# A change to a kernel

A Trainium2 kernel in raw Bass. Each change is traced through the code before it is run; then its result is given, and at the end why.

## The inputs

From the reference program:

~~~python
kernel_name = 'mk_perceiver_d1_seqx_r4_9be328'
~~~

The reference program's inputs, by name, type and shape:

~~~text
x: float32 [16, 64, 256]
ctx_1024: float32 [16, 1601, 256]
L0_xattn_Wq: float32 [256, 256]
L0_xattn_bq: float32 [256]
L0_xattn_Wk: float32 [256, 256]
L0_xattn_bk: float32 [256]
L0_xattn_Wv: float32 [256, 256]
L0_xattn_bv: float32 [256]
L0_xattn_Wo: float32 [256, 256]
L0_xattn_bo: float32 [256]
L0_attn_Wqkv: float32 [256, 768]
L0_attn_bqkv: float32 [768]
L0_attn_Wout: float32 [256, 256]
L0_attn_bout: float32 [256]
L0_ffn_wg: float32 [256, 8]
L0_ffn_W: float32 [8, 256, 256]
L0_ffn_b: float32 [8, 256]
~~~

## The kernel

This version passes the check below. Parts that the changes do not touch are left out, as marked.

~~~python
import numpy as np
import concourse.bass as bass
from concourse import mybir
from contextlib import ExitStack
P = 128
D = 256
KT = D // P
HEADS = 16
DH = D // HEADS
B = 16
SQ = 64
SK = 1601
NCH = -(-SK // P)
SKP = SK + SK % 2
LAST = SK - (NCH - 1) * P
HP = HEADS // 2
TILES = B * SQ // P
E = 8
CAP = B * SQ // E
EPS = 1e-5
VW = 66
OW = 65
NPAR = 4
NSB = 2
QSENT = 16 * 3 * 4
LANES = 2
ROUNDS = TILES // LANES
C_ID, C_TRI, C_MASK, C_J, C_DESC, C_ROPE = 0, 128, 256, 264, 266, 274
NCONST = C_ROPE + 2 * DH
NPIECE = -(-SK // 512)
KUNITS = KT * NPIECE
VUNITS = -(-NCH // 2)
NKV = KUNITS + VUNITS
FULL = SK // 512
MUNITS = 2 * (4 * FULL + 1)
NM = MUNITS + 2
KV_SLOTS = [[0, 1], [2, 3], [8, 9], [4, 5], [6], [10, 7], [], [11], [12], [13], [], [], [14]]
M_COUNT = [0, 0, 0, 3, 1, 2, 2, 4, 4, 3, 2, 2, 3]
M_SLOTS = [list(range(sum(M_COUNT[:k]), sum(M_COUNT[:k + 1]))) for k in range(NCH)]
PE_ORDER, PE_FIRST = '0mKm1mwWKm', 'K0RmmKm1wKWm'
DVE_ORDER, DVE_FIRST = 'mpammKmK', 'KmapmKKmm'
ACT_ORDER, ACT_FIRST = '0K1K', 'KR0K1K'
LOW_AT = [0, 0, 0, 4]
SHIFT_SLOT = 10
SHIFT_POS = [M_SLOTS[SHIFT_SLOT][0], NM - 1]
def max_unit(m):
    half, nth = divmod(m, 4 * FULL + 1)
    if nth < 4 * FULL:
        return [(0, 4 * half + nth // FULL, nth % FULL)]
    rest = SK - FULL * 512
    return [(j * rest, 4 * half + j, FULL) for j in range(4)]
def q_at(hp):
    return 2 * (hp % 4) + hp // 4
def front_pos(m):
    return m + (m >= SHIFT_POS[0])
KV_POS = {u: n for n, u in enumerate(u for slot in KV_SLOTS for u in slot)}
GPS_CHUNKS = [2, 4, 5, 6, 7, 8, 9, 10, 11, 12]
DVE_CHUNKS = [k for k in range(NCH) if k not in GPS_CHUNKS]
LAST_GPS = [0, 3, 6, 9]
LAST_DVE = [k for k in range(NCH) if k not in LAST_GPS]
def piece(n):
    return n * 512, min(512, SK - n * 512)
def keys_of(k):
    return k * P, (P if k < NCH - 1 else LAST)
ONES2 = float(np.array([0x3F803F80], np.uint32).view(np.float32)[0])
class Step:
    def __init__(self, i, u):
        self.i, self.u, self.par = i, u, u % 2
        self.front = i is not None or u < B
        self.attend = i is not None or 1 <= u <= B
        self.tail = i is not None or u >= 2
    def at(self, n, c):
        return n * self.u + c if self.i is None else self.i * (2 * n) + (n * self.u + c)
    def half(self, c):
        return self.u // 2 + c if self.i is None else self.i + (self.u // 2 + c)
def low_chunks(step, back):
    last = step.i is None and step.u - back == B - 1
    return (LAST_GPS, LAST_DVE) if last else (GPS_CHUNKS, DVE_CHUNKS)
def wait(eng, sem, step, n, c):
    if step.i is None and n * step.u + c <= 0:
        return
    assert n * step.u + c > 0
    eng.wait_ge(sem, step.at(n, c))
def run_steps(emit, last):
    for u in range(last):
        emit(Step(None, u))
def last_use(k, slots_now, slots_before):
    for j in range(k - 1, -1, -1):
        if slots_now[j] == slots_now[k]:
            return j
    n = len(slots_before)
    for j in range(n - 1, -1, -1):
        if slots_before[j] == slots_now[k]:
            return j - n
    raise ValueError(k)
S_BANK = [h % NSB for h in range(2 * NCH)]
P_SLOT = [[(k + par) % NPAR for k in range(NCH)] for par in range(2)]
S_PREV = [last_use(h, S_BANK, S_BANK) for h in range(2 * NCH)]
P_PREV = [[last_use(k, P_SLOT[par], P_SLOT[1 - par]) for k in range(NCH)] for par in range(2)]
def build(nc, x, ctxT, wqT, wkT, wvT, bqk, woT, wqkv, wout, brows, wg, weT, be, consts, ones2, out):
    f32, bf16 = mybir.dt.float32, mybir.dt.bfloat16
    ALU, ACT, AX = mybir.AluOpType, mybir.ActivationFunctionType, mybir.AxisListType
    ctx = ExitStack()
    with ctx:
        def sb(name, shape, dt=f32):
            return ctx.enter_context(nc.sbuf_tensor(name, shape, dt))
        def sem(name):
            return ctx.enter_context(nc.semaphore(name))
        cst = sb("cst", [P, NCONST])
        ident, tri = cst[:, C_ID:C_ID + P], cst[:, C_TRI:C_TRI + P]
        mask8, jmask = cst[:, C_MASK:C_MASK + 8], cst[:, C_J:C_J + 2]
# ... lines 112 to 114 left out
        half_neg = sb("half_neg", [P, TILES])
        x_all = sb("x_all", [P, TILES * D])
# ... lines 117 to 121 left out
        kstack = [sb(f"kstack{p}", [P, HP, SKP], bf16) for p in range(2)]
        vstack = [sb(f"vstack{p}", [P, NCH, HP, VW], bf16) for p in range(2)]
        qstack = [sb(f"qstack{p}", [P, HP, P], bf16) for p in range(2)]
        prob = [sb(f"prob{p}", [P, HP * P]) for p in range(NPAR)]
        plow = [sb(f"plow{p}", [P, HP * P], bf16) for p in range(NPAR)]
# ... lines 127 to 133 left out
        w_f = [att_all[:, n * KT * D:(n + 1) * KT * D].rearrange("p (k n) -> p k n", k=KT) for n in range(2)]
        w_hi = [sb(f"w_hi{n}", [P, KT, D], bf16) for n in range(2)]
        w_lo = [sb(f"w_lo{n}", [P, KT, D], bf16) for n in range(2)]
        bcol = sb("bcol", [P, 2, KT])
        bq4 = sb("bq4", [P, KT])
        wq_sb = prob[0][:, 0:KT * D].rearrange("p (k n) -> p k n", k=KT)
        h0 = prob[1][:, :].rearrange("p (t n) -> p t n", n=D)
        h0T = [cbuf[1][:, k, 0:B * SQ] for k in range(KT)]
        qT = [prob[2], prob[3]]
        qhi = [plow[0], plow[1]]
        qlo = [plow[2], plow[3]]
        qbd_hi = kstack[1][:, 0:4, :].rearrange("p a n -> p (a n)")[:, 0:B * 2 * P]\
            .rearrange("p (b t c) -> p b t c", b=B, t=KT)
        qbd_lo = kstack[1][:, 4:8, :].rearrange("p a n -> p (a n)")[:, 0:B * 2 * P]\
            .rearrange("p (b t c) -> p b t c", b=B, t=KT)
        q_dram = nc.dram_tensor("q_stacked", [B, 96, HP, P], bf16, kind="Internal").ap()
        st0 = sb("st0", [P, TILES, 6])
        mv0 = sb("mv0", [P, TILES, 2])
        ve0 = sb("ve0", [P, TILES])
        rs0 = sb("rs0", [P, TILES])
        wo_sb = sb("wo_sb", [P, KT, D])
        wqkv_sb = sb("wqkv_sb", [P, KT, 3 * D])
        wqkv_low = sb("wqkv_low", [P, KT, 3 * D], bf16)
        wout_sb = sb("wout_sb", [P, KT, D])
        wg_sb = sb("wg_sb", [P, KT, E])
        be_sb = sb("be_sb", [E, D])
        brow = sb("brow", [P, 6, D])
# ... lines 161 to 167 left out
        def carve(n):
            r = min(r for r in range(len(rooms)) if used[r] + n <= rooms[r].shape[1])
            used[r] += n
            return rooms[r][:, used[r] - n:used[r]]
# ... lines 172 to 184 left out
        def lane_tiles(name, shape):
            return [sb(f"{name}_{n}", shape) for n in lanes]
# ... lines 187 to 190 left out
        before = lane_tiles("before", [P, E])
# ... lines 192 to 194 left out
        ps_kv = ctx.enter_context(nc.psum_tensor("ps_kv", [P, 2, 512], f32))
        ps_front = ctx.enter_context(nc.psum_tensor("ps_front", [P, 2, 512], f32))
        ps_score = ctx.enter_context(nc.psum_tensor("ps_score", [P, NSB, 512], f32))
        ps_out = ctx.enter_context(nc.psum_tensor("ps_out", [P, 2, 512], f32))
        f_bank = [[pair[:, n, :] for n in range(2)] for pair in (ps_kv, ps_front)]
        b_bank = [[pair[:, n, :] for n in range(2)] for pair in (ps_score, ps_out)]
        ld_ones, qhi_rdy, qbd_hi_rdy = sem("ld_ones"), sem("qhi_rdy"), sem("qbd_hi_rdy")
        ld_x, ld_c, ld_w, ld_wq, ld_b, ld_t, ld_e = (
            sem(n) for n in ("ld_x", "ld_c", "ld_w", "ld_wq", "ld_b", "ld_t", "ld_e"))
        ones_set, chain0, ve0_rdy, rs0_rdy = (sem(n) for n in ("ones_set", "chain0", "ve0_rdy", "rs0_rdy"))
        fills_set = sem("fills_set")
        h0_rdy, h0T_ps, h0T_rdy, q_ps, qbd_lo_rdy, q_sent, w_rdy = (
            sem(n) for n in ("h0_rdy", "h0T_ps", "h0T_rdy", "q_ps", "qbd_lo_rdy", "q_sent", "w_rdy"))
        c_loaded = [sem("c_loaded0"), sem("c_loaded1")]
        q_loaded = sem("q_loaded")
# ... lines 210 to 233 left out
        def added(p, n):
            return p * E + n
        def values(eng, p, back=0):
            due = [p * LANES + (n + 1 - back * LANES) for n in lanes]
            return due if isinstance(p, int) else [eng.snap(value) for value in due]
        def rounds(eng, emit):
            emit(0, values(eng, 0), None)
            with eng.Fori(1, ROUNDS) as p:
                emit(p, values(eng, p), values(eng, p, 1))
            emit(ROUNDS, None, values(eng, ROUNDS, 1))
        block = ctx.enter_context(nc.Block())
        def high(a):
            return a.bitcast(bf16)[:, 1::2]
        def kv_bank(step, u):
            return ps_kv[:, (KV_POS[u] + NKV * step.par) % 2, :]
        def c_high(par, k, n0, n):
            return cbuf[par][:, k, :].bitcast(bf16)[:, 2 * n0 + 1:2 * (n0 + n):2]
        def p_high(slot, c0, n):
            return prob[slot][:, :].bitcast(bf16)[:, 2 * c0 + 1:2 * (c0 + n):2]
        @block.sync
        def _(sp):
            sp.dma_start(x_all[:, :].rearrange("p (t d) -> p t d", t=TILES),
                         x.rearrange("(t p) d -> p t d", p=P)).then_inc(ld_x, 16)
            sp.dma_start(wq_sb, wqT.rearrange("(k p) n -> p k n", p=P)).then_inc(ld_wq, 16)
            sp.dma_start(cbuf[0][:, :, :], ctxT[0].rearrange("(k p) n -> p k n", p=P)).then_inc(c_loaded[0], 16)
            def steps(step):
                par = step.par
                now, nxt = step.at(1, 0), step.at(1, 2)
                wait(sp, score_done, step, 2 * NCH, -2 * NCH)
                src = q_dram[bass.ds(now, 1)] if step.i is not None else q_dram[step.u:step.u + 1]
                sp.dma_start(qstack[par][0:96, :, :], src[0]).then_inc(q_loaded, 16)
                for t in range(KT):
                    wait(sp, kv_free, step, NKV, KV_POS[NPIECE * (t + 1) - 1] + 1)
                    for r in range(4):
                        for g, src in enumerate((khigh, klow, khigh)):
                            sp.dma_start(kstack[par][32 * g:32 * g + 32, 4 * t + r, 0:SK],
                                         src[32 * r:32 * r + 32, t, 0:SK]).then_inc(k_stacked[4 * t + r], 16)
                if step.i is not None or step.u + 2 < B:
                    wait(sp, kv_done, step, NKV, NKV)
                    src = ctxT[nxt] if step.i is None else ctxT[bass.ds(nxt, 1)][0]
                    sp.dma_start(cbuf[par][:, :, :], src.rearrange("(k p) n -> p k n", p=P))\
                        .then_inc(c_loaded[par], 16)
            sp.dma_start(kstack[0][96:98, :, :].rearrange("p a n -> p (a n)").bitcast(f32), ones2).then_inc(ld_ones, 16)
            sp.wait_ge(q_ps, 4)
            sp.dma_start(cbuf[1][:, :, :], ctxT[1].rearrange("(k p) n -> p k n", p=P)).then_inc(c_loaded[1], 16)
            sp.wait_ge(qbd_hi_rdy, 2)
            for g, parts in enumerate((qbd_hi, qbd_hi, qbd_lo)):
                if g == 2:
                    sp.wait_ge(qbd_lo_rdy, 2)
                for r in range(4):
                    sp.dma_start(q_dram[:, 32 * g:32 * g + 32, 2 * r:2 * r + 2, :].rearrange("b q t c -> q b (t c)"),
                                 parts[32 * r:32 * r + 32, :, :, :].rearrange("q b t c -> q b (t c)"))\
                        .then_inc(q_sent, 16)
            sp.wait_ge(q_sent, QSENT)
            sp.dma_start(kstack[1][96:98, :, :].rearrange("p a n -> p (a n)").bitcast(f32), ones2).then_inc(ld_ones, 16)
            run_steps(steps, B)
            sp.wait_ge(kv_done, NKV * B)
            for k in range(KT):
                sp.dma_start(we_sb[k].rearrange("p (e n) -> p e n", e=E),
                             weT.rearrange("e (k p) n -> k p e n", p=P)[k]).then_inc(ev["out"] if k else ld_e, 16)
            with sp.Fori(0, ROUNDS) as p:
                due = values(sp, p)
                for n in lanes:
                    row = sp.snap(p * (LANES * P) + n * P)
                    sp.wait_ge(ev["y"], due[n])
                    sp.wait_ge(ld_x, 16)
                    sp.dma_start(out[bass.ds(row, P), :], b_y[n]).then_inc(ev["out"], 16)
            sp.wait_ge(ev["out"], 16 * TILES + 16)
        @block.gpsimd
        def _(pool):
            nc.gpsimd.memset(ones_f[:, :], 1.0).then_inc(ones_set, 1)
            nc.gpsimd.memset(half_neg[:, :], -0.5).then_inc(ones_set, 1)
            pool.dma_start(cst[:, :], consts).then_inc(ld_c, 16)
            pool.dma_start(w_f[0][:, :, :], wkT.rearrange("(k p) n -> p k n", p=P)).then_inc(ld_w, 16)
            pool.dma_start(w_f[1][:, :, :], wvT.rearrange("(k p) n -> p k n", p=P)).then_inc(ld_w, 16)
            pool.dma_start(bcol[:, :, :], bqk).then_inc(ld_b, 16)
            pool.wait_ge(ones_set, 2)
            pool.wait_ge(ve0_rdy, 1)
            nc.gpsimd.tensor_tensor(rs0[:, :], ve0[:, :], half_neg[:, :], ALU.pow).then_inc(rs0_rdy, 1)
            pool.dma_start(wo_sb[:, :, :], woT.rearrange("(k p) n -> p k n", p=P)).then_inc(ld_t, 16)
            pool.dma_start(wqkv_sb[:, :, :], wqkv.rearrange("(k p) n -> p k n", p=P)).then_inc(ld_t, 16)
            pool.dma_start(wout_sb[:, :, :], wout.rearrange("(k p) n -> p k n", p=P)).then_inc(ld_t, 16)
            pool.dma_start(wg_sb[:, :, :], wg.rearrange("(k p) n -> p k n", p=P)).then_inc(ld_t, 16)
            pool.dma_start(be_sb[:, :], be).then_inc(ld_t, 16)
            pool.dma_start(brow[:, :, :].rearrange("p a n -> p (a n)"), brows.partition_broadcast(P)).then_inc(ld_t, 16)
            def low_context(par, quarter):
                k, (a, n) = quarter // 2, ((0, 801), (801, 800))[quarter % 2]
                nc.gpsimd.tensor_tensor(clow[par][:, k, a:a + n], cbuf[par][:, k, a:a + n], c_high(par, k, a, n),
                                        ALU.subtract).then_inc(clow_done, 1)
            pool.wait_ge(c_loaded[0], 16)
            for quarter in range(4):
                low_context(0, quarter)
            pool.wait_ge(ld_t, 16 * 6)
            for k in range(KT):
                nc.gpsimd.tensor_tensor(wqkv_low[:, k, :], wqkv_sb[:, k, :], high(wqkv_sb[:, k, :]), ALU.subtract)\
                    .then_inc(wqkv_rdy, 1)
            def steps(step):
                par = step.par
                if step.i is not None or step.u + 1 < B:
                    pool.wait_ge(c_loaded[1 - par], ctx_value(step))
                    wait(pool, kv_done, step, NKV, 0)
                    for quarter in range(4):
                        if LOW_AT[quarter] == 0 or not step.attend:
                            low_context(1 - par, quarter)
                if step.attend:
                    b = 1 - par
                    for nth, k in enumerate(low_chunks(step, 1)[0]):
                        if step.i is not None or step.u + 1 < B:
                            for quarter in range(4):
                                if nth and LOW_AT[quarter] == nth:
                                    low_context(1 - par, quarter)
                        _, n = keys_of(k)
                        slot = P_SLOT[b][k]
                        wait(pool, exp_done, step, 2 * NCH, 2 * k + 2 - 2 * NCH)
                        wait(pool, pv_done, step, NCH, P_PREV[b][k] + 1 - NCH)
                        nc.gpsimd.tensor_tensor(plow[slot][0:n, :], prob[slot][0:n, :], p_high(slot, 0, HP * P)[0:n],
                                                ALU.subtract).then_inc(plow_gps, 1)
            def ctx_value(step):
                loads = 16 * ((step.u + 1) // 2 + 1)
                return loads if step.i is None else step.i * 16 + loads
            run_steps(steps, B + 2)
            def inverse_roots(a, due):
                for n in lanes:
                    pool.wait_ge(ev["var" + a], due[n])
                    nc.gpsimd.tensor_tensor(rs[a][n][:, :], ve[a][n][:, :], half_neg[:, 0:1], ALU.pow)\
                        .then_inc(ev["rs" + a], 1)
            def low_rows(a, low, rows, high_rows, due):
                for n in lanes:
                    pool.wait_ge(ev[f"h{a}H"], due[n])
                    nc.gpsimd.tensor_tensor(flat3(low[n]), flat3(rows[n]), flat3(high_rows[n]), ALU.subtract)\
                        .then_inc(ev[f"h{a}L"], 1)
            def emit(p, front, back):
# ... lines 366 to 379 left out
                if front:
# ... lines 381 to 389 left out
                    for n in lanes:
                        pool.wait_ge(ev["x1"], front[n])
                        if back:
                            pool.wait_ge(ev["x2"], back[n])
                        nc.gpsimd.tensor_tensor(b_res[n], f_x[n], brow[:, 5, :], ALU.add).then_inc(ev["res"], 1)
            pool.wait_ge(att_done, 2 * B)
            rounds(pool, emit)
        @block.tensor
        def _(pe):
            pe.wait_ge(ld_c, 16)
            for t in range(TILES):
                pe.wait_ge(h0_rdy, t + 1)
                if t >= 2:
                    pe.wait_ge(h0T_rdy, t - 1)
                for k in range(KT):
                    mm = nc.tensor.transpose(ps_front[:, t % 2, k * P:(k + 1) * P],
                                             h0[:, t % 4, k * P:(k + 1) * P], ident)
                mm.then_inc(h0T_ps, 1)
            pe.wait_ge(ld_wq, 16)
            pe.wait_ge(h0T_rdy, TILES)
            for o in range(KT):
                for half in range(2):
                    for k, hT in enumerate(h0T):
                        mm = nc.tensor.matmul(ps_score[:, half, :] if o == 0 else ps_out[:, half, :],
                                              wq_sb[:, k, o * P:(o + 1) * P], hT[:, half * 512:half * 512 + 512],
                                              start=(k == 0), stop=(k == KT - 1))
                    mm.then_inc(q_ps, 1)
            pe.wait_ge(w_rdy, 4)
            def project(step, u):
                par = step.par
# ... lines 420 to 439 left out
            def max_scores(step, m):
                par = step.par
                ps = ps_front[:, front_pos(m) % 2, :]
                bank_free(step, front_pos(m))
                if m == 0:
                    wait(pe, q_loaded, step, 16, 16)
                for at, hp, n in max_unit(m):
                    n0, nn = piece(n)
                    if n == 0:
# ... lines 449 to 452 left out
            def bank_free(step, pos, back=0):
                pos, back = (pos - 2, back) if pos >= 2 else (pos - 2 + NM, back + 1)
                if pos in SHIFT_POS:
                    wait(pe, shift_copied, step, 2, SHIFT_POS.index(pos) + 1 - 2 * back)
                else:
                    wait(pe, m_free, step, MUNITS, pos - (pos > SHIFT_POS[0]) + 1 - MUNITS * back)
            def shift_rows(step, half, back):
                wait(pe, shift_ready, step, 2, half + 1 - 2 * back)
                bank_free(step, SHIFT_POS[half], back)
                for j in range(4):
                    mm = nc.tensor.matmul(ps_front[96:98, SHIFT_POS[half] % 2, j * P:(j + 1) * P],
                                          mparts[:, 4 * half + j, :], ident_bf[:, :], start=True, stop=True,
                                          tile_position=(0, 96))
                mm.then_inc(shift_done, 1)
# ... lines 467 to 501 left out
            def steps(step):
                def weigh_part(k, half):
                    if k >= 2 and step.attend:
                        weigh(step, k - 2, 1, half)
                    if k < 2 and step.tail:
                        weigh(step, NCH - 2 + k, 2, half)
                for k in range(NCH):
                    ms = list(M_SLOTS[k]) if step.front else []
                    kv = list(KV_SLOTS[k]) if step.front else []
                    if k == 0 and step.front:
                        pe.wait_ge(c_loaded[step.par], step.half(1) * 16)
                        wait(pe, clow_done, step, 4, 4)
                    if k == 0 and step.i is None and step.u == 1:
                        pe.wait_ge(fills_set, 2)
                        pe.wait_ge(ld_ones, 32)
                    if k == SHIFT_SLOT and step.front:
                        shift_rows(step, 0, 0)
                    for what in PE_FIRST if k == 0 else PE_ORDER:
                        if what == "m" and ms:
                            max_scores(step, ms.pop(0))
                        if what == "K" and kv:
                            project(step, kv.pop(0))
                        if what == "R" and step.attend:
                            shift_rows(step, 1, 1)
                        if what in "01" and step.attend:
                            score_half(step, 2 * k + int(what))
                        if what in "wW":
                            weigh_part(k, "wW".index(what))
            run_steps(steps, B + 2)
            def transposes(dst, src, need, done, value):
                pe.wait_ge(ev[need], value)
                for j in range(src.shape[1] // P):
                    mm = nc.tensor.transpose(dst[:, j * P:(j + 1) * P], src[:, j * P:(j + 1) * P], ident)
                mm.then_inc(ev[done], 1)
            def product(dst, lhsT, rhs, done):
                for k in range(KT):
                    mm = nc.tensor.matmul(dst, lhsT[:, k, :], rhs(k), start=(k == 0), stop=(k == KT - 1))
                mm.then_inc(done, 1)
            def product3(dst, rows_high, rows_low, w, w_low, done, low_event, value):
                for k in range(KT):
                    for part, rhs in enumerate((high(w(k)), w_low(k))):
                        nc.tensor.matmul(dst, rows_high[:, k, :], rhs, start=(k == 0 and part == 0), stop=False)
                pe.wait_ge(ev[low_event], value)
                for k in range(KT):
                    mm = nc.tensor.matmul(dst, rows_low[:, k, :], high(w(k)), start=False, stop=(k == KT - 1))
                mm.then_inc(done, 1)
            def experts(n, pair, value):
                if pair == 0:
                    pe.wait_ge(ev["h2H"], value)
                cols = slice(2 * pair * D, 2 * (pair + 1) * D)
                product3(b_bank[n][pair % 2], b_high[n], b_low[n], lambda k: we_sb[k][:, cols],
                         lambda k: we_low[k][:, cols], e_ps[pair], "h2L", value)
# ... lines 554 to 631 left out
            rounds(pe, emit)
        @block.scalar
        def _(act):
            for t in range(TILES):
                act.wait_ge(h0T_ps, t + 1)
                for k, hT in enumerate(h0T):
                    cp = nc.scalar.copy(hT[:, t * P:(t + 1) * P], ps_front[:, t % 2, k * P:(k + 1) * P])
                cp.then_inc(h0T_rdy, 1)
            act.wait_ge(qhi_rdy, 1)
            for o in range(KT):
                for j in range(2):
                    cp = nc.scalar.activation(qbd_hi[:, :, o, j * SQ:(j + 1) * SQ],
                                              qhi[o][:, :].rearrange("p (b q) -> p b q", b=B), ACT.Copy,
                                              scale=jmask[:, j:j + 1])
                cp.then_inc(qbd_hi_rdy, 1)
            def high_part(step, u):
                par = step.par
                wait(act, kv_done, step, NKV, KV_POS[u] + 1)
                if u < KUNITS:
                    t, n = divmod(u, NPIECE)
                    n0, nn = piece(n)
                    if n == 0:
                        for r in range(4):
                            wait(act, k_stacked[4 * t + r], step, 48, 0)
                    nc.scalar.activation(khigh[:, t, n0:n0 + nn], kv_bank(step, u)[:, 0:nn], ACT.Identity,
                                         bias=bcol[:, 1, t:t + 1]).then_inc(high_done, 1)
                else:
                    c0 = 2 * (u - KUNITS)
                    nch = min(2, NCH - c0)
                    rows = P if c0 + nch < NCH else LAST
                    if u == KUNITS:
                        wait(act, pv_done, step, NCH, -NCH)
                    nc.scalar.copy(vstack[par][0:rows, c0:c0 + nch, :, 0:32],
                                   kv_bank(step, u)[0:rows, 0:nch * D].rearrange("p (c h d) -> p c h d", c=nch, h=HP))\
                        .then_inc(high_done, 1)
            def exponentials(step, h):
                k, e = divmod(h, 2)
                b = 1 - step.par
                _, nn = keys_of(k)
                slot = P_SLOT[b][k]
                wait(act, score_done, step, 2 * NCH, h + 1 - 2 * NCH)
                if e == 0:
                    wait(act, pv_done, step, NCH, P_PREV[b][k] + 1 - NCH)
                nc.scalar.activation(prob[slot][0:nn, e * 512:e * 512 + 512], ps_score[0:nn, S_BANK[h], :], ACT.Exp)\
                    .then_inc(exp_done, 1)
            def copy_shift(step, half, back):
                wait(act, shift_done, step, 2, half + 1 - 2 * back)
                nc.scalar.copy(qstack[(step.par + back) % 2][96:98, half::2, :],
                               ps_front[96:98, SHIFT_POS[half] % 2, :].rearrange("p (h c) -> p h c", h=4))\
                    .then_inc(shift_copied, 1)
            def steps(step):
                for k in range(NCH):
                    kv = list(KV_SLOTS[k]) if step.front else []
                    if k == SHIFT_SLOT and step.front:
                        copy_shift(step, 0, 0)
                    if k == 2 and step.tail:
                        wait(act, pv_done, step, NCH, -NCH)
                        nc.scalar.copy(osb2[:, :, :], ps_out[:, :, 0:4 * OW]).then_inc(out_copied, 1)
                    for what in ACT_FIRST if k == 0 else ACT_ORDER:
                        if what == "K" and kv:
                            high_part(step, kv.pop(0))
                        if what == "R" and step.attend:
                            copy_shift(step, 1, 1)
                        if what in "01" and step.attend:
                            exponentials(step, 2 * k + int(what))
            run_steps(steps, B + 2)
            def evacuate(dst, src, need, done, value):
                act.wait_ge(ev[need], value)
                nc.scalar.copy(dst, src).then_inc(ev[done], 1)
            def transposed(rows, src, name, due, high_rows=None):
                for n in lanes:
                    evacuate(flat3(rows[n]), src[n][:, 0:D], name + "T_ps", name + "T", due[n])
                    if high_rows:
                        nc.scalar.copy(flat3(high_rows[n]), src[n][:, 0:D]).then_inc(ev[name + "H"], 1)
            def emit(p, front, back):
                if back:
# ... lines 708 to 728 left out
                for n in lanes if front else ():
                    for g in range(2):
                        act.wait_ge(ev[f"pT_ps{g}"], front[n])
                        cp = nc.scalar.copy(flat3(pT[n])[:, g * 512:(g + 1) * 512], f_bank[n][g])
                    cp.then_inc(ev["pT"], 1)
            rounds(act, emit)
        @block.vector
        def _(dve):
            count = [0]
            def link(ins):
                count[0] += 1
                ins.then_inc(chain0, 1)
                dve.wait_ge(chain0, count[0])
            for p in range(2):
                nc.vector.memset(vstack[p][:, :, :, 64:66], 1.0).then_inc(fills_set, 1)
            dve.wait_ge(ld_x, 16)
            for t in range(TILES):
                st = nc.vector.bn_stats(st0[:, t, :], x_all[:, t * D:(t + 1) * D])
            link(st)
            for t in range(TILES):
                ag = nc.vector.bn_aggr(mv0[:, t, :], st0[:, t, :])
            link(ag)
            nc.vector.tensor_scalar_add(ve0[:, :], mv0[:, :, 1], EPS).then_inc(ve0_rdy, 1)
            dve.wait_ge(ld_b, 16)
            nc.vector.tensor_scalar_mul(bq4[:, :], bcol[:, 0, :], DH ** -0.5)
            dve.wait_ge(ld_c, 16)
            nc.vector.tensor_copy(ident_bf[:, :], ident)
            dve.wait_ge(rs0_rdy, 1)
            for t in range(TILES):
                if t >= 4:
                    dve.wait_ge(h0T_ps, t - 3)
                nc.vector.tensor_scalar(h0[:, t % 4, :], x_all[:, t * D:(t + 1) * D], mv0[:, t, 0:1], rs0[:, t:t + 1],
                                        ALU.subtract, ALU.mult).then_inc(h0_rdy, 1)
            dve.wait_ge(ld_w, 32)
            for n in range(2):
                nc.vector.tensor_copy(w_hi[n][:, :, :], w_f[n][:, :, :]).then_inc(w_rdy, 1)
            dve.wait_ge(w_rdy, 2)
            for n in range(2):
                nc.vector.tensor_tensor(w_lo[n][:, :, :], w_f[n][:, :, :], w_hi[n][:, :, :], ALU.subtract)\
                    .then_inc(w_rdy, 1)
            for o in range(KT):
                for half in range(2):
                    dve.wait_ge(q_ps, 2 * o + half + 1)
                    last = nc.vector.tensor_scalar(
                        qT[o][:, half * 512:half * 512 + 512], ps_score[:, half, :] if o == 0 else ps_out[:, half, :],
                        DH ** -0.5, bq4[:, o:o + 1], ALU.mult, ALU.add)
            link(last)
            for o in range(KT):
                last = nc.vector.tensor_copy(qhi[o][:, :], qT[o][:, :])
            last.then_inc(qhi_rdy, 1)
            dve.wait_ge(qhi_rdy, 1)
            for o in range(KT):
                last = nc.vector.tensor_tensor(qlo[o][:, :], qT[o][:, :], qhi[o][:, :], ALU.subtract)
            link(last)
            for o in range(KT):
                for j in range(2):
                    last = nc.vector.tensor_scalar(qbd_lo[:, :, o, j * SQ:(j + 1) * SQ],
                                                   qlo[o][:, :].rearrange("p (b q) -> p b q", b=B),
                                                   jmask[:, j:j + 1], None, ALU.mult)
                last.then_inc(qbd_lo_rdy, 1)
            nc.vector.memset(before[0][:, :], 0.0).then_inc(ev["before"], 1)
            def low_prob(step, k):
                b = 1 - step.par
                _, nn = keys_of(k)
                slot = P_SLOT[b][k]
                wait(dve, exp_done, step, 2 * NCH, 2 * k + 2 - 2 * NCH)
                wait(dve, pv_done, step, NCH, P_PREV[b][k] + 1 - NCH)
                nc.vector.tensor_tensor(plow[slot][0:nn, :], prob[slot][0:nn, :], p_high(slot, 0, HP * P)[0:nn],
                                        ALU.subtract).then_inc(plow_dve, 1)
            def low_part(step, u):
                par = step.par
# ... lines 800 to 816 left out
            def maximum(step, m):
                wait(dve, m_done, step, MUNITS, m + 1)
                ps = ps_front[:, front_pos(m) % 2, :]
                unit = max_unit(m)
                _, hp, n = unit[0]
                _, nn = piece(n)
                nc.vector.reduce_max(maxes[:, hp:hp + len(unit), n],
                                     ps[:, 0:len(unit) * nn].rearrange("p (h k) -> p h k", k=nn), AX.X).then_inc(m_free, 1)
                if m % (MUNITS // 2) == MUNITS // 2 - 1:
                    shift(step, m // (MUNITS // 2))
# ... lines 827 to 851 left out
            def steps(step):
                for k in range(NCH):
                    ms = list(M_SLOTS[k]) if step.front else []
                    kv = list(KV_SLOTS[k]) if step.front else []
                    for what in DVE_FIRST if k == 0 else DVE_ORDER:
                        if what == "m" and ms:
                            maximum(step, ms.pop(0))
                        if what == "K" and kv:
                            low_part(step, kv.pop(0))
                        if what == "p" and step.attend and k >= 1 and k - 1 in low_chunks(step, 1)[1]:
                            low_prob(step, k - 1)
                        if what == "a" and k == 3 and step.tail:
                            attended(step)
                if step.attend and NCH - 1 in low_chunks(step, 1)[1]:
                    low_prob(step, NCH - 1)
            run_steps(steps, B + 2)
            def tt(out_, a, b, op, done, value, need=()):
                for name in need:
                    dve.wait_ge(ev[name], value)
                nc.vector.tensor_tensor(out_, a, b, op).then_inc(ev[done], 1)
            def moments(n, a, x_rows, value):
                dve.wait_ge(ev["x" + a], value)
                nc.vector.bn_stats(stats[a][n][:, :], x_rows).then_inc(ev["stats" + a], 1)
                dve.wait_ge(ev["stats" + a], value)
                nc.vector.tensor_copy(spare[n][:, :], x_rows[:, 0:1])
                nc.vector.bn_aggr(mv[a][n][:, :], stats[a][n][:, :]).then_inc(ev["agg" + a], 1)
                dve.wait_ge(ev["agg" + a], value)
                nc.vector.tensor_scalar_add(ve[a][n][:, :], mv[a][n][:, 1:2], EPS).then_inc(ev["var" + a], 1)
            def normalised(n, a, x_rows, dst, value):
                dve.wait_ge(ev["rs" + a], value)
                nc.vector.tensor_scalar(dst, x_rows, mv[a][n][:, 0:1], rs[a][n][:, :], ALU.subtract, ALU.mult)\
                    .then_inc(ev["h" + a], 1)
# ... lines 884 to 903 left out
            def count(n, due):
                tt(before[(n + 1) % LANES][:, :], before[n][:, :], mask[n][:, :], ALU.add, "before", due[n],
                   ("mask", "before"))
            def weights(n, due):
                dve.wait_ge(ev["ex"], due)
                nc.vector.reciprocal(gate[n][:, :], lsum[n][:, :]).then_inc(ev["gate"], 1)
                dve.wait_ge(ev["loc_ps"], due)
                nc.vector.scalar_tensor_tensor(keep[n][:, :], locations(n), float(CAP), mask[n][:, :], ALU.is_lt,
                                               ALU.mult).then_inc(ev["keep"], 1)
                dve.wait_ge(ev["keep"], due)
                dve.wait_ge(ev["gate"], due)
                nc.vector.tensor_scalar(wgt[n][:, :], keep[n][:, :], gate[n][:, :], None, ALU.mult).then_inc(ev["wgt"], 1)
# ... lines 916 to 1017 left out
_INS = ["x", "ctxT", "wqT", "wkT", "wvT", "bqk", "woT", "wqkv", "wout", "brows", "wg", "weT", "be", "consts", "ones2"]
# ... lines 1019 to 1032 left out
def kernel(**inputs):
# ... lines 1034 to 1053 left out
    for name in _INS:
        v = _np.ascontiguousarray(arrays[name])
        ins[f"in_{name}"] = v
        args.append(nc.dram_tensor(f"in_{name}", v.shape, _mybir.dt.from_np(v.dtype), kind="ExternalInput").ap())
    args.append(nc.dram_tensor("out_0", (B * SQ, D), _mybir.dt.float32, kind="ExternalOutput").ap())
# ... lines 1059 to 1062 left out
~~~

## The check

Each version is built for the chip and then run in the instruction-level simulator with its race detector on. The run must end, and the outputs must be finite and agree with the reference within bounds. A version can fail by a data race, a semaphore race, a deadlock, NaN or inf, wrong values, a read of memory that it has not written, or a refusal by the build. The simulator fills memory that was never written with NaN and refuses most reads of bytes that still belong to an earlier tile.

## Change 1, to the kernel above

~~~diff
--- before.py
+++ after.py
@@ -23,6 +23,8 @@
 NPAR = 4
 NSB = 2
 QSENT = 16 * 3 * 4
+QFIRST = 16 * 3 * 4
+HALF = TILES // 2
 LANES = 2
 ROUNDS = TILES // LANES
 C_ID, C_TRI, C_MASK, C_J, C_DESC, C_ROPE = 0, 128, 256, 264, 266, 274
@@ -140,8 +142,6 @@
         h0 = prob[1][:, :].rearrange("p (t n) -> p t n", n=D)
         h0T = [cbuf[1][:, k, 0:B * SQ] for k in range(KT)]
         qT = [prob[2], prob[3]]
-        qhi = [plow[0], plow[1]]
-        qlo = [plow[2], plow[3]]
         qbd_hi = kstack[1][:, 0:4, :].rearrange("p a n -> p (a n)")[:, 0:B * 2 * P]\
             .rearrange("p (b t c) -> p b t c", b=B, t=KT)
         qbd_lo = kstack[1][:, 4:8, :].rearrange("p a n -> p (a n)")[:, 0:B * 2 * P]\
@@ -198,10 +198,10 @@
         ps_out = ctx.enter_context(nc.psum_tensor("ps_out", [P, 2, 512], f32))
         f_bank = [[pair[:, n, :] for n in range(2)] for pair in (ps_kv, ps_front)]
         b_bank = [[pair[:, n, :] for n in range(2)] for pair in (ps_score, ps_out)]
-        ld_ones, qhi_rdy, qbd_hi_rdy = sem("ld_ones"), sem("qhi_rdy"), sem("qbd_hi_rdy")
-        ld_x, ld_c, ld_w, ld_wq, ld_b, ld_t, ld_e = (
-            sem(n) for n in ("ld_x", "ld_c", "ld_w", "ld_wq", "ld_b", "ld_t", "ld_e"))
-        ones_set, chain0, ve0_rdy, rs0_rdy = (sem(n) for n in ("ones_set", "chain0", "ve0_rdy", "rs0_rdy"))
+        ld_ones, qT_rdy, qbd_hi_rdy = (sem(n) for n in ("ld_ones", "qT_rdy", "qbd_hi_rdy"))
+        ld_x, ld_x2, ld_c, ld_w, ld_wq, ld_b, ld_t, ld_e = (
+            sem(n) for n in ("ld_x", "ld_x2", "ld_c", "ld_w", "ld_wq", "ld_b", "ld_t", "ld_e"))
+        ones_set, chain0, var0_rdy, rs0_rdy = (sem(n) for n in ("ones_set", "chain0", "var0_rdy", "rs0_rdy"))
         fills_set = sem("fills_set")
         h0_rdy, h0T_ps, h0T_rdy, q_ps, qbd_lo_rdy, q_sent, w_rdy = (
             sem(n) for n in ("h0_rdy", "h0T_ps", "h0T_rdy", "q_ps", "qbd_lo_rdy", "q_sent", "w_rdy"))
@@ -252,16 +252,20 @@
             return prob[slot][:, :].bitcast(bf16)[:, 2 * c0 + 1:2 * (c0 + n):2]
         @block.sync
         def _(sp):
-            sp.dma_start(x_all[:, :].rearrange("p (t d) -> p t d", t=TILES),
-                         x.rearrange("(t p) d -> p t d", p=P)).then_inc(ld_x, 16)
+            sp.dma_start(x_all[:, 0:HALF * D].rearrange("p (t d) -> p t d", t=HALF),
+                         x.rearrange("(t p) d -> p t d", p=P)[:, 0:HALF, :]).then_inc(ld_x, 16)
             sp.dma_start(wq_sb, wqT.rearrange("(k p) n -> p k n", p=P)).then_inc(ld_wq, 16)
             sp.dma_start(cbuf[0][:, :, :], ctxT[0].rearrange("(k p) n -> p k n", p=P)).then_inc(c_loaded[0], 16)
             def steps(step):
                 par = step.par
-                now, nxt = step.at(1, 0), step.at(1, 2)
+                nxt = step.at(1, 2)
                 wait(sp, score_done, step, 2 * NCH, -2 * NCH)
-                src = q_dram[bass.ds(now, 1)] if step.i is not None else q_dram[step.u:step.u + 1]
-                sp.dma_start(qstack[par][0:96, :, :], src[0]).then_inc(q_loaded, 16)
+                if step.u == 1:
+                    sp.wait_ge(q_sent, QSENT)
+                    sp.dma_start(kstack[1][96:98, :, :].rearrange("p a n -> p (a n)").bitcast(f32), ones2)\
+                        .then_inc(ld_ones, 16)
+                if step.u:
+                    sp.dma_start(qstack[par][0:96, :, :], q_dram[step.u]).then_inc(q_loaded, 16)
                 for t in range(KT):
                     wait(sp, kv_free, step, NKV, KV_POS[NPIECE * (t + 1) - 1] + 1)
                     for r in range(4):
@@ -276,16 +280,11 @@
             sp.dma_start(kstack[0][96:98, :, :].rearrange("p a n -> p (a n)").bitcast(f32), ones2).then_inc(ld_ones, 16)
             sp.wait_ge(q_ps, 4)
             sp.dma_start(cbuf[1][:, :, :], ctxT[1].rearrange("(k p) n -> p k n", p=P)).then_inc(c_loaded[1], 16)
-            sp.wait_ge(qbd_hi_rdy, 2)
             for g, parts in enumerate((qbd_hi, qbd_hi, qbd_lo)):
-                if g == 2:
-                    sp.wait_ge(qbd_lo_rdy, 2)
+                sp.wait_ge(qbd_lo_rdy if g == 2 else qbd_hi_rdy, KT)
                 for r in range(4):
-                    sp.dma_start(q_dram[:, 32 * g:32 * g + 32, 2 * r:2 * r + 2, :].rearrange("b q t c -> q b (t c)"),
-                                 parts[32 * r:32 * r + 32, :, :, :].rearrange("q b t c -> q b (t c)"))\
-                        .then_inc(q_sent, 16)
-            sp.wait_ge(q_sent, QSENT)
-            sp.dma_start(kstack[1][96:98, :, :].rearrange("p a n -> p (a n)").bitcast(f32), ones2).then_inc(ld_ones, 16)
+                    sp.dma_start(qstack[0][32 * g:32 * g + 32, 2 * r:2 * r + 2, :], parts[32 * r:32 * r + 32, 0, :, :])\
+                        .then_inc(q_loaded, 16)
             run_steps(steps, B)
             sp.wait_ge(kv_done, NKV * B)
             for k in range(KT):
@@ -297,25 +296,19 @@
                     row = sp.snap(p * (LANES * P) + n * P)
                     sp.wait_ge(ev["y"], due[n])
                     sp.wait_ge(ld_x, 16)
+                    sp.wait_ge(ld_x2, 16)
                     sp.dma_start(out[bass.ds(row, P), :], b_y[n]).then_inc(ev["out"], 16)
             sp.wait_ge(ev["out"], 16 * TILES + 16)
         @block.gpsimd
         def _(pool):
             nc.gpsimd.memset(ones_f[:, :], 1.0).then_inc(ones_set, 1)
             nc.gpsimd.memset(half_neg[:, :], -0.5).then_inc(ones_set, 1)
-            pool.dma_start(cst[:, :], consts).then_inc(ld_c, 16)
-            pool.dma_start(w_f[0][:, :, :], wkT.rearrange("(k p) n -> p k n", p=P)).then_inc(ld_w, 16)
-            pool.dma_start(w_f[1][:, :, :], wvT.rearrange("(k p) n -> p k n", p=P)).then_inc(ld_w, 16)
-            pool.dma_start(bcol[:, :, :], bqk).then_inc(ld_b, 16)
             pool.wait_ge(ones_set, 2)
-            pool.wait_ge(ve0_rdy, 1)
-            nc.gpsimd.tensor_tensor(rs0[:, :], ve0[:, :], half_neg[:, :], ALU.pow).then_inc(rs0_rdy, 1)
-            pool.dma_start(wo_sb[:, :, :], woT.rearrange("(k p) n -> p k n", p=P)).then_inc(ld_t, 16)
-            pool.dma_start(wqkv_sb[:, :, :], wqkv.rearrange("(k p) n -> p k n", p=P)).then_inc(ld_t, 16)
-            pool.dma_start(wout_sb[:, :, :], wout.rearrange("(k p) n -> p k n", p=P)).then_inc(ld_t, 16)
-            pool.dma_start(wg_sb[:, :, :], wg.rearrange("(k p) n -> p k n", p=P)).then_inc(ld_t, 16)
-            pool.dma_start(be_sb[:, :], be).then_inc(ld_t, 16)
-            pool.dma_start(brow[:, :, :].rearrange("p a n -> p (a n)"), brows.partition_broadcast(P)).then_inc(ld_t, 16)
+            for half in range(2):
+                cols = slice(HALF * half, HALF * half + HALF)
+                pool.wait_ge(var0_rdy, half + 1)
+                nc.gpsimd.tensor_tensor(rs0[:, cols], ve0[:, cols], half_neg[:, cols], ALU.pow).then_inc(rs0_rdy, 1)
+            pool.wait_ge(h0_rdy, TILES)
             def low_context(par, quarter):
                 k, (a, n) = quarter // 2, ((0, 801), (801, 800))[quarter % 2]
                 nc.gpsimd.tensor_tensor(clow[par][:, k, a:a + n], cbuf[par][:, k, a:a + n], c_high(par, k, a, n),
@@ -323,6 +316,12 @@
             pool.wait_ge(c_loaded[0], 16)
             for quarter in range(4):
                 low_context(0, quarter)
+            pool.dma_start(wo_sb[:, :, :], woT.rearrange("(k p) n -> p k n", p=P)).then_inc(ld_t, 16)
+            pool.dma_start(wqkv_sb[:, :, :], wqkv.rearrange("(k p) n -> p k n", p=P)).then_inc(ld_t, 16)
+            pool.dma_start(wout_sb[:, :, :], wout.rearrange("(k p) n -> p k n", p=P)).then_inc(ld_t, 16)
+            pool.dma_start(wg_sb[:, :, :], wg.rearrange("(k p) n -> p k n", p=P)).then_inc(ld_t, 16)
+            pool.dma_start(be_sb[:, :], be).then_inc(ld_t, 16)
+            pool.dma_start(brow[:, :, :].rearrange("p a n -> p (a n)"), brows.partition_broadcast(P)).then_inc(ld_t, 16)
             pool.wait_ge(ld_t, 16 * 6)
             for k in range(KT):
                 nc.gpsimd.tensor_tensor(wqkv_low[:, k, :], wqkv_sb[:, k, :], high(wqkv_sb[:, k, :]), ALU.subtract)\
@@ -406,9 +405,9 @@
                                              h0[:, t % 4, k * P:(k + 1) * P], ident)
                 mm.then_inc(h0T_ps, 1)
             pe.wait_ge(ld_wq, 16)
-            pe.wait_ge(h0T_rdy, TILES)
-            for o in range(KT):
-                for half in range(2):
+            for half in range(2):
+                pe.wait_ge(h0T_rdy, HALF * (half + 1))
+                for o in range(KT):
                     for k, hT in enumerate(h0T):
                         mm = nc.tensor.matmul(ps_score[:, half, :] if o == 0 else ps_out[:, half, :],
                                               wq_sb[:, k, o * P:(o + 1) * P], hT[:, half * 512:half * 512 + 512],
@@ -442,7 +441,7 @@
                 ps = ps_front[:, front_pos(m) % 2, :]
                 bank_free(step, front_pos(m))
                 if m == 0:
-                    wait(pe, q_loaded, step, 16, 16)
+                    wait(pe, q_loaded, step, 16, QFIRST)
                 for at, hp, n in max_unit(m):
                     n0, nn = piece(n)
                     if n == 0:
@@ -632,18 +631,35 @@
             rounds(pe, emit)
         @block.scalar
         def _(act):
+            act.dma_start(cst[:, :], consts).then_inc(ld_c, 16)
+            act.dma_start(x_all[:, HALF * D:TILES * D].rearrange("p (t d) -> p t d", t=HALF),
+                          x.rearrange("(t p) d -> p t d", p=P)[:, HALF:TILES, :]).then_inc(ld_x2, 16)
+            act.dma_start(bcol[:, :, :], bqk).then_inc(ld_b, 16)
+            act.dma_start(w_f[0][:, :, :], wkT.rearrange("(k p) n -> p k n", p=P)).then_inc(ld_w, 16)
+            act.dma_start(w_f[1][:, :, :], wvT.rearrange("(k p) n -> p k n", p=P)).then_inc(ld_w, 16)
             for t in range(TILES):
                 act.wait_ge(h0T_ps, t + 1)
                 for k, hT in enumerate(h0T):
                     cp = nc.scalar.copy(hT[:, t * P:(t + 1) * P], ps_front[:, t % 2, k * P:(k + 1) * P])
                 cp.then_inc(h0T_rdy, 1)
-            act.wait_ge(qhi_rdy, 1)
-            for o in range(KT):
-                for j in range(2):
-                    cp = nc.scalar.activation(qbd_hi[:, :, o, j * SQ:(j + 1) * SQ],
-                                              qhi[o][:, :].rearrange("p (b q) -> p b q", b=B), ACT.Copy,
-                                              scale=jmask[:, j:j + 1])
-                cp.then_inc(qbd_hi_rdy, 1)
+            act.wait_ge(ld_w, 32)
+            for n in range(2):
+                nc.scalar.copy(w_hi[n][:, :, :], w_f[n][:, :, :]).then_inc(w_rdy, 1)
+            for half in range(2):
+                for o in range(KT):
+                    act.wait_ge(qT_rdy, KT * half + o + 1)
+                    for j in range(2):
+                        cp = nc.scalar.activation(
+                            qbd_hi[:, half * HALF * 2:(half + 1) * HALF * 2, o, j * SQ:(j + 1) * SQ],
+                            qT[o][:, half * 512:half * 512 + 512].rearrange("p (b q) -> p b q", q=SQ), ACT.Copy,
+                            scale=jmask[:, j:j + 1])
+                    cp.then_inc(qbd_hi_rdy, 1)
+            def send_q(n):
+                g, r = divmod(n, 4)
+                parts = qbd_lo if g == 2 else qbd_hi
+                act.wait_ge(qbd_lo_rdy if g == 2 else qbd_hi_rdy, 2 * KT)
+                act.dma_start(q_dram[:, 32 * g:32 * g + 32, 2 * r:2 * r + 2, :].rearrange("b q t c -> q b (t c)"),
+                              parts[32 * r:32 * r + 32, :, :, :].rearrange("q b t c -> q b (t c)")).then_inc(q_sent, 16)
             def high_part(step, u):
                 par = step.par
                 wait(act, kv_done, step, NKV, KV_POS[u] + 1)
@@ -687,6 +703,8 @@
                     if k == 2 and step.tail:
                         wait(act, pv_done, step, NCH, -NCH)
                         nc.scalar.copy(osb2[:, :, :], ps_out[:, :, 0:4 * OW]).then_inc(out_copied, 1)
+                    if step.u == 0 and k:
+                        send_q(k - 1)
                     for what in ACT_FIRST if k == 0 else ACT_ORDER:
                         if what == "K" and kv:
                             high_part(step, kv.pop(0))
@@ -741,51 +759,47 @@
                 dve.wait_ge(chain0, count[0])
             for p in range(2):
                 nc.vector.memset(vstack[p][:, :, :, 64:66], 1.0).then_inc(fills_set, 1)
-            dve.wait_ge(ld_x, 16)
-            for t in range(TILES):
-                st = nc.vector.bn_stats(st0[:, t, :], x_all[:, t * D:(t + 1) * D])
-            link(st)
-            for t in range(TILES):
-                ag = nc.vector.bn_aggr(mv0[:, t, :], st0[:, t, :])
-            link(ag)
-            nc.vector.tensor_scalar_add(ve0[:, :], mv0[:, :, 1], EPS).then_inc(ve0_rdy, 1)
             dve.wait_ge(ld_b, 16)
             nc.vector.tensor_scalar_mul(bq4[:, :], bcol[:, 0, :], DH ** -0.5)
             dve.wait_ge(ld_c, 16)
             nc.vector.tensor_copy(ident_bf[:, :], ident)
-            dve.wait_ge(rs0_rdy, 1)
-            for t in range(TILES):
-                if t >= 4:
-                    dve.wait_ge(h0T_ps, t - 3)
-                nc.vector.tensor_scalar(h0[:, t % 4, :], x_all[:, t * D:(t + 1) * D], mv0[:, t, 0:1], rs0[:, t:t + 1],
-                                        ALU.subtract, ALU.mult).then_inc(h0_rdy, 1)
-            dve.wait_ge(ld_w, 32)
-            for n in range(2):
-                nc.vector.tensor_copy(w_hi[n][:, :, :], w_f[n][:, :, :]).then_inc(w_rdy, 1)
+            for half, loaded in enumerate((ld_x, ld_x2)):
+                tiles = range(HALF * half, HALF * half + HALF)
+                dve.wait_ge(loaded, 16)
+                for t in tiles:
+                    st = nc.vector.bn_stats(st0[:, t, :], x_all[:, t * D:(t + 1) * D])
+                link(st)
+                for t in tiles:
+                    ag = nc.vector.bn_aggr(mv0[:, t, :], st0[:, t, :])
+                link(ag)
+                cols = slice(HALF * half, HALF * half + HALF)
+                nc.vector.tensor_scalar_add(ve0[:, cols], mv0[:, cols, 1], EPS).then_inc(var0_rdy, 1)
+            for half in range(2):
+                tiles = range(HALF * half, HALF * half + HALF)
+                dve.wait_ge(rs0_rdy, half + 1)
+                for t in tiles:
+                    if t >= 4:
+                        dve.wait_ge(h0T_ps, t - 3)
+                    nc.vector.tensor_scalar(h0[:, t % 4, :], x_all[:, t * D:(t + 1) * D], mv0[:, t, 0:1],
+                                            rs0[:, t:t + 1], ALU.subtract, ALU.mult).then_inc(h0_rdy, 1)
             dve.wait_ge(w_rdy, 2)
             for n in range(2):
                 nc.vector.tensor_tensor(w_lo[n][:, :, :], w_f[n][:, :, :], w_hi[n][:, :, :], ALU.subtract)\
                     .then_inc(w_rdy, 1)
-            for o in range(KT):
-                for half in range(2):
-                    dve.wait_ge(q_ps, 2 * o + half + 1)
-                    last = nc.vector.tensor_scalar(
-                        qT[o][:, half * 512:half * 512 + 512], ps_score[:, half, :] if o == 0 else ps_out[:, half, :],
-                        DH ** -0.5, bq4[:, o:o + 1], ALU.mult, ALU.add)
-            link(last)
-            for o in range(KT):
-                last = nc.vector.tensor_copy(qhi[o][:, :], qT[o][:, :])
-            last.then_inc(qhi_rdy, 1)
-            dve.wait_ge(qhi_rdy, 1)
-            for o in range(KT):
-                last = nc.vector.tensor_tensor(qlo[o][:, :], qT[o][:, :], qhi[o][:, :], ALU.subtract)
-            link(last)
-            for o in range(KT):
-                for j in range(2):
-                    last = nc.vector.tensor_scalar(qbd_lo[:, :, o, j * SQ:(j + 1) * SQ],
-                                                   qlo[o][:, :].rearrange("p (b q) -> p b q", b=B),
-                                                   jmask[:, j:j + 1], None, ALU.mult)
-                last.then_inc(qbd_lo_rdy, 1)
+            for half in range(2):
+                cols = slice(half * 512, half * 512 + 512)
+                for o in range(KT):
+                    dve.wait_ge(q_ps, KT * half + o + 1)
+                    nc.vector.tensor_scalar(qT[o][:, cols], (ps_score if o == 0 else ps_out)[:, half, :], DH ** -0.5,
+                                            bq4[:, o:o + 1], ALU.mult, ALU.add).then_inc(qT_rdy, 1)
+                for o in range(KT):
+                    dve.wait_ge(qT_rdy, KT * half + o + 1)
+                    dve.wait_ge(qbd_hi_rdy, KT * half + o + 1)
+                    for j in range(2):
+                        part = (slice(None), slice(half * HALF * 2, (half + 1) * HALF * 2), o, slice(j * SQ, (j + 1) * SQ))
+                        low = nc.vector.scalar_tensor_tensor(qbd_lo[part], qT[o][:, cols].rearrange("p (b q) -> p b q", q=SQ),
+                                                             jmask[:, j:j + 1], qbd_hi[part], ALU.mult, ALU.subtract)
+                    low.then_inc(qbd_lo_rdy, 1)
             nc.vector.memset(before[0][:, :], 0.0).then_inc(ev["before"], 1)
             def low_prob(step, k):
                 b = 1 - step.par
~~~

### Trace

1. The diff, hunk by hunk.
   - Constants: adds `QFIRST` = 192 and `HALF` = 4.
   - Drops the `qhi`/`qlo` views of `plow`.
   - Semaphores: `qhi_rdy` and `ve0_rdy` give way to `qT_rdy` and `var0_rdy`; `ld_x2` is new.
   - Sync: `x_all` is loaded by halves. Step 0's `qstack[0]` comes straight from `qbd_hi`/`qbd_lo` (kstack[1]) by 12 DMAs. Later steps read `q_dram[step.u]`. The `q_sent` wait and the second `ones2` DMA move into step 1. The final loop also waits on `ld_x2`.
   - Gpsimd: small loads leave; `rs0` is computed by halves; adds an `h0_rdy` wait; the `ld_t` DMAs come after `low_context`.
   - Tensor: q matmuls become half-major; the `q_loaded` threshold is 16u + 192.
   - Scalar: issues `cst`, the second x half, `bcol`, `w_f`; makes `w_hi`; forms `qbd_hi` from `qT` by halves; `send_q` in step 0.
   - Vector: statistics, h0, qT and qbd_lo by halves.

2. Loads. `x.rearrange(...)[:, 0:HALF, :]` fills columns 0..1023 and the other DMA 1024..2047, so they are disjoint. Vector waits `for half, loaded in enumerate((ld_x, ld_x2))` before each half's `bn_stats`. `cst` is now issued by scalar; the tensor engine and vector both wait `ld_c` 16. Do scalar's reads of `jmask` and `bcol` have an order? Scalar passes `h0T_ps`, behind the tensor engine's `ld_c` wait, and `qT_rdy`, behind vector's `ld_b` wait. Ordered.

3. Statistics by halves. Half 0: vector writes `ve0[:, 0:4]` and raises `var0_rdy` to 1; gpsimd waits 1, writes `rs0[:, 0:4]`, `rs0_rdy` = 1. Half 1 does the same on columns 4..7, disjoint from what vector reads in half 0. `mv0` is settled by `link(ag)`, which waits on `chain0`. `half_neg` is covered by `pool.wait_ge(ones_set, 2)`. The moved `bq4` write precedes four `link` waits on later vector instructions, and its first reader is much further on.

4. h0 and transposes. Tiles 0..3 fill the four `h0` slots; t = 4 waits `h0T_ps` 1, t = 7 waits 4, so slot reuse is guarded. The new `pool.wait_ge(h0_rdy, TILES)` needs all eight tiles, which need `h0T_ps` 4 and `rs0_rdy` 2. Both `rs0` halves are issued by gpsimd before that wait, and beyond them the tensor engine's transposes need scalar's copies, nothing more from gpsimd. No cycle.

5. q matmuls. half 0 waits `h0T_rdy` 4, meaning columns 0..511 of both `h0T`. Order of `q_ps`: (0,o0)=1, (0,o1)=2, (1,o0)=3, (1,o1)=4. Vector waits `KT * half + o + 1` = 1, 2, 3, 4: they match. Banks are `ps_score`[half] and `ps_out`[half], each 512 fp32 = 2 KiB, so writes in half 1 do not meet vector's reads of half 0. `cbuf[1]` is reloaded after `q_ps` 4, when every reader of `h0T` is done.

6. w_hi. Scalar waits `ld_w` 32, the sum of two DMAs, then raises `w_rdy` to 2; vector waits 2, raises it to 4; the tensor engine waits 4. Scalar does this after all `h0T` copies and before waiting on `qT_rdy`. Vector's `qT` writes follow its `w_rdy` 2 wait, which scalar meets without vector. No cycle. `w_f` lives in `att_all`; scalar's reads end before vector's `w_rdy` wait.

7. qbd. Each half is 8 batches: `qbd_hi[:, 0:8, o, j*64:...]` is [128, 8, 64], and `qT[o][:, 0:512]` with q=64 is [128, 8, 64]. Vector waits `qT_rdy` 1, 2 then 3, 4 for its own writes, and `qbd_hi_rdy` at the same counts for scalar's. The new operation gives `qT * jmask - qbd_hi`: for mask 1 the residual, for mask 0 zero. Both tensor inputs are SBUF and start at partition 0, and the scalar is a [P, 1] column of `cst`, so the quadrant hazard of the Trainium skill ("VectorE: DVE Perf Modes") does not arise. `qbd_hi_rdy` and `qbd_lo_rdy` each end at 4.

8. First `qstack[0]` load. For g 0 and 1 sync waits `qbd_hi_rdy` 2, and for g 2 `qbd_lo_rdy` 2: half 0, both o, so batch 0 is written. Destination `[32, 2, 128]` equals source `parts[32r:32r+32, 0, :, :]`, the mapping `q_dram` had. Twelve DMAs give 192, and `wait(pe, q_loaded, step, 16, QFIRST)` asks 192 at u=0, 208 at u=1, 432 at u=15. Supply is 192 + 15·16 = 432.

9. Could step 1's increment fill in for an unfinished one of the twelve? Sync issues step 1's load only after step 0's `wait(sp, kv_done, step, NKV, NKV)` = 15. The tensor engine's order puts the first `max_scores` in slot 3, because `M_COUNT` begins 0, 0, 0, 3, before `project` in that slot and later. With `kv_done` at 15, the 192 wait has passed. At step 2, `score_done` 26 is only reached after slot 3 of step 1, hence past the 208 wait. The counts do not mix. The body of `project` is partly left out; its increment of `kv_done` is inferred from its consumers.

10. Overwriting kstack[1]. Step 1's `ones2` DMA writes partitions 96:98, read by two sets of DMAs. Scalar's twelve `send_q` transfers are covered by `sp.wait_ge(q_sent, QSENT)` = 192. The twelve direct ones have no wait on sync itself. Is that a race? By step 9, `kv_done` 15 lies behind the tensor engine's `q_loaded` 192, and the full count means the data landed (DMA page of the Trainium skill). The order is carried transitively. The step 1 stacking of K into kstack[1] comes later in sync's stream.

11. `send_q`. In step 0, k = 1..12 gives n = 0..11, all twelve. Each waits for 4 on `qbd_hi_rdy` or `qbd_lo_rdy`; scalar's own four are earlier in its stream and vector's four are in its preamble. `q_dram` is read from step 1 after `q_sent` 192. Does the tensor engine's `ld_ones` 32 wait at step 1 hang? Sync needs step 0's `kv_done` and `q_sent`, both reached without tensor step 1. It is met.

12. Removed waits. Previously `q_loaded` implied all of qbd; now only half 0. Who orders half 1's reads of `ps_score`/`ps_out` against step 1's scores? The tensor engine's `ld_ones` 32 follows `q_sent`, which follows `qbd_lo_rdy` 4, behind every vector read. Likewise scalar's exponentials over `prob[2]`, `prob[3]` in step 1 follow scalar's own `qbd_lo_rdy` 4 wait in `send_q(8)`. `plow` has no preamble user left.

13. Moved gpsimd loads. `pool.wait_ge(ld_t, 16 * 6)` still follows all six before `wqkv_low`. The later phase is partly left out (emit), but the DMAs still complete before gpsimd's step loop. Both DMA issuers used for transfers, SP and ACT, copy without cast or accumulate, as the DMA page allows.

14. Weighing. Counts agree at first, middle and last trips, and no wait cycle appears. The riskiest access is step 1's `ones2` write over kstack[1] beside the direct `qstack[0]` reads; `wait(sp, kv_done, step, NKV, NKV)` after the tensor engine's `q_loaded` wait closes it. Remaining doubt sits in left-out lines. The forecast is a pass.

Verdict before the run: it passes the check (chance of passing: 85 in 100).

### Result

The version passed the check.

## Why change 1 passed

A near version failed with a data race:

~~~text
PsumBankConflict: PSUM bank conflict (core 0): Activation READ(ps_score) and the earlier DVE READ(ps_score) both use PSUM bank 4, partitions 0-31, and nothing orders them: the earlier instruction is DVE instruction #35 and engine Activation is only synchronized with DVE instructions through #32.
[cut]
~~~

From that version to this one (the hunks that bear on the fault; 6 others are left out):

~~~diff
--- before.py
+++ after.py
@@ -642,13 +646,12 @@
             for n in range(2):
                 nc.scalar.copy(w_hi[n][:, :, :], w_f[n][:, :, :]).then_inc(w_rdy, 1)
-            act.wait_ge(qconst_rdy, 3)
             for half in range(2):
                 for o in range(KT):
-                    act.wait_ge(q_ps, KT * half + o + 1)
+                    act.wait_ge(qT_rdy, KT * half + o + 1)
                     for j in range(2):
                         cp = nc.scalar.activation(
                             qbd_hi[:, half * HALF * 2:(half + 1) * HALF * 2, o, j * SQ:(j + 1) * SQ],
-                            (ps_score if o == 0 else ps_out)[:, half, :].rearrange("p (b q) -> p b q", q=SQ),
-                            ACT.Identity, scale=qscale[:, j:j + 1], bias=qbias[:, j, o:o + 1])
+                            qT[o][:, half * 512:half * 512 + 512].rearrange("p (b q) -> p b q", q=SQ), ACT.Copy,
+                            scale=jmask[:, j:j + 1])
                     cp.then_inc(qbd_hi_rdy, 1)
             def send_q(n):
~~~

The change could most easily have broken where the half-wise q result leaves PSUM. In the near version scalar waited on `q_ps` and read `(ps_score if o == 0 else ps_out)[:, half, :]` itself. Vector reads the same banks for `qT`, in this version also after only a `q_ps` wait; the hunks shown do not print its lines in the near version, but the message reports its read of `ps_score` there. Both engines were therefore released by the same matmul, with nothing between them.

The message names that pair of reads: Activation and DVE, both of `ps_score`, bank 4, with Activation synchronized only through DVE #32 and the other read at #35. With two banks each for `ps_kv` and `ps_front`, bank 4 is half 0 of `ps_score`, so o = 0.

Here scalar waits `act.wait_ge(qT_rdy, KT * half + o + 1)` and takes its input from `qT[o]`, which is SBUF. Vector is then the only preamble reader of those banks, and `qT_rdy` follows its read.

The rule comes from the message and from the Trainium skill's PSUM page: two engines must not access one bank and quadrant at once, reads against reads included. That page reports PSUM_COLLISION and wrong data on trn2. The near version on a chip: not run.

The trace in hindsight. The forecast was right. Step 7 came closest: it has vector wait on `qT_rdy`, but it never asks about two readers of one bank. Step 5 tests only matmul writes against vector's reads, and step 12 only later scores. The final step calls the `ones2` write riskiest, which is not what the near run broke on.

Step 13 is false in "Both DMA issuers used for transfers, SP and ACT": gpsimd also issues six, the `ld_t` loads that step discusses. Step 6 is too strong in "which scalar meets without vector": scalar's `h0T` copies come first and need vector's `h0`, but vector issues those before its `w_rdy` wait, so there is still no cycle. The other counts hold on recount: NKV 15, `q_loaded` 192, 208 and 432, twelve `send_q` transfers.

Steps 9 and 10 rested on the `kv_done` increment in `project`, partly left out; the pass fits it.

To carry over. When a PSUM result is given a second consumer on another engine, check that the two reads of that bank are ordered, or that the second engine reads an SBUF copy behind the first one's semaphore; a shared wait on the matmul does not order them.
